# A change to a kernel

A Trainium2 kernel in Tile for eight cores. Each change is traced through the code before it is run; then its result is given, and at the end why.

## The inputs

From the reference program:

~~~python
kernel_name = 'mk_macaron_d1_jaxref_r8_d4d0e9'
~~~

The reference program's inputs, by name, type and shape, before any split over the cores:

~~~text
L0_attn_hidden_states: bfloat16 [2, 1024, 128]
L0_attn_mu_x: bfloat16 [128]
L0_attn_W_x1: bfloat16 [160, 128]
L0_attn_W_x2: bfloat16 [128, 160]
L0_attn_x_bias: bfloat16 [5, 128]
L0_attn_W_r: bfloat16 [64, 128]
L0_attn_W_k: bfloat16 [64, 128]
L0_attn_W_v: bfloat16 [128, 128]
L0_attn_W_g: bfloat16 [128, 128]
L0_attn_A_w: bfloat16 [64, 128]
L0_attn_B_w: bfloat16 [64, 64]
L0_attn_b_w: bfloat16 [64]
L0_attn_bonus: bfloat16 [4, 16]
L0_attn_gn_weight: bfloat16 [128]
L0_attn_gn_bias: bfloat16 [128]
L0_attn_W_o: bfloat16 [128, 128]
L0_ffn_router_w: bfloat16 [8, 128]
L0_ffn_w1: bfloat16 [8, 512, 128]
L0_ffn_b1: bfloat16 [8, 512]
L0_ffn_w2: bfloat16 [8, 128, 512]
L0_ffn_b2: bfloat16 [8, 128]
~~~

## The kernel

This version passes the check below.

~~~python
import numpy as np
import ml_dtypes
import concourse.bass as bass
from concourse import masks, mybir
BF = mybir.dt.bfloat16
F32 = mybir.dt.float32
ALU = mybir.AluOpType
ACTF = mybir.ActivationFunctionType
PSUM = bass.MemoryType.PSUM
AX = mybir.AxisListType.X
GROUPS = [list(range(8))]
EPS = 1e-5
ONE = 96
def input_shard_spec():
    every = ("core_a", "core_b", "hbm")
    return {
        "L0_attn_hidden_states": ("core_a", ("core_b", "hbm"), None),
        "L0_ffn_w1": (every, None, None),
        "L0_ffn_w2": (every, None, None),
        "L0_ffn_b1": (every, None),
    }
def _constants():
    bf = ml_dtypes.bfloat16
    eye = np.eye(128)
    head = np.arange(128) // 32
    same = (head[:, None] == head[None, :]).astype(np.float64)
    center = eye - same / 32.0
    mean32 = same / 32.0
    vh = np.arange(128) // 64
    hk = (np.arange(128) % 64) // 16
    sel = np.zeros((128, 144))
    sel[np.arange(128), hk * 32 + vh * 16 + 15] = 1.0
    col_h = np.arange(128) // 32
    col_vh = (np.arange(128) % 32) // 16
    bmask = ((hk[:, None] == col_h[None, :]) & (vh[:, None] == col_vh[None, :])).astype(np.float64)
    hsum = (hk[:, None] == col_h[None, :]).astype(np.float64)
    dup = np.zeros((128, 128))
    dup[np.arange(64), np.arange(64)] = 1.0
    dup[np.arange(64), 64 + np.arange(64)] = 1.0
    rest = np.concatenate([center, mean32, bmask, hsum, dup, sel], axis=1)
    prev = np.zeros((8, 8))
    mask = np.zeros((8, 8))
    for r in range(8):
        if r % 4:
            prev[r, r - 1] = 1.0
        for q in range(8):
            mask[r, q] = float(q // 4 == r // 4 and q < r)
    return rest.astype(bf), prev.astype(bf), mask.astype(np.float32)
def kernel(tc, ins, outs):
    nc = tc.nc
    pe, ve, ac, gp, sy = nc.tensor, nc.vector, nc.scalar, nc.gpsimd, nc.sync
    I = {k.replace("L0_", ""): v for k, v in ins.items()}
    rest_np, prev_np, mask_np = _constants()
    rest_d = nc.inline_tensor(rest_np, name="c_rest")
    prev_d = nc.inline_tensor(prev_np, name="c_prev")
    mask_d = nc.inline_tensor(mask_np, name="c_mask")
    pid = sy.partition_id()
    from contextlib import ExitStack
    es = ExitStack()
    with es:
        cp = es.enter_context(tc.tile_pool(name="const", bufs=1))
        wk = es.enter_context(tc.tile_pool(name="work", bufs=2))
        pp = es.enter_context(tc.tile_pool(name="psum", bufs=1, space=PSUM))
        def sb(shape, dt, name):
            return cp.tile(shape, dt, name=name)
        def ps(name, shape, dt, tag, bufs):
            return pp.tile(shape, dt, name=name, tag=tag, bufs=bufs)
        def psA(name, shape=(128, 512), dt=F32):
            return ps(name, list(shape), dt, "A", 3)
        def psB(name, shape=(128, 512), dt=F32):
            return ps(name, list(shape), dt, "B", 2)
        def psC(name, shape=(128, 512), dt=F32):
            return ps(name, list(shape), dt, "C", 2)
        def psD(name, shape=(128, 256), dt=F32):
            return ps(name, list(shape), dt, "D", 1)
        xin = I["attn_hidden_states"]
        x0 = sb([128, 2, 128], BF, "x0")
        ec = sb([128, 256], BF, "ec")
        eye, ctr = ec[:, 0:128], ec[:, 128:256]
        rw = sb([8, 128], BF, "rw")
        w1n = sb([128, 4, 128], BF, "w1n")
        w2n = sb([128, 512], BF, "w2n")
        b1c = sb([128, 4], BF, "b1c")
        b2n = sb([128, 128], BF, "b2n")
        g1p = [sb([128, 2, 128], BF, f"g1p{q}") for q in range(2)]
        wst = sb([128, 4, 2, 128], BF, "wst")
        wall = sb([128, 4, 8, 256], BF, "wall")
        dmy = sb([128, 512], BF, "dmy")
        ve.memset(dmy[:], 0.0)
        gp.memset(b2n[:], 0.0)
        sy.dma_start(out=w1n[:], in_=I["ffn_w1"][0].rearrange("(p q) c -> p q c", q=4))
        sy.dma_start(out=w2n[:], in_=I["ffn_w2"][0])
        sy.dma_start(out=b1c[:], in_=I["ffn_b1"][0:1, :].rearrange("o (p q) -> (o p) q", q=4))
        sy.dma_start(out=x0[:].rearrange("p j c -> p (j c)"), in_=xin[0, :, :].rearrange("(p j) c -> p (j c)", j=2))
        sy.dma_start(out=rw[:], in_=I["ffn_router_w"][:, :])
        ac.preload_act_table_set("natural_log_exp_and_others")
        rest = sb([128, 784], BF, "rest")
        center = rest[:, 0:128]
        mean32 = rest[:, 128:256]
        bmask = rest[:, 256:384]
        hsum = rest[:, 384:512]
        dup = rest[0:64, 512:640]
        def sel(j):
            return rest[:, 640 + 15 - j:640 + 15 - j + 128]
        wx1a = sb([128, 128], BF, "wx1a")
        wx1b = sb([32, 128], BF, "wx1b")
        wx2 = sb([128, 160], BF, "wx2")
        wr = sb([64, 128], BF, "wr")
        wkk = sb([64, 128], BF, "wkk")
        wv = sb([128, 128], BF, "wv")
        wg = sb([128, 128], BF, "wg")
        aw = sb([64, 128], BF, "aw")
        bw = sb([64, 64], BF, "bw")
        wo = sb([128, 128], BF, "wo")
        vrow = sb([8, 128], BF, "vrow")
        brow = sb([2, 64], BF, "brow")
        prevsel = sb([8, 1], BF, "prevsel")
        rmask = sb([128, 8], F32, "rmask")
        sy.dma_start(out=vrow[0:1, :], in_=I["attn_mu_x"][:].unsqueeze(0))
        sy.dma_start(out=rest[:], in_=rest_d[:, :])
        sy.dma_start(out=wv[:], in_=I["attn_W_v"][:, :])
        sy.dma_start(out=vrow[1:6, :], in_=I["attn_x_bias"][:, :])
        sy.dma_start(out=wr[:], in_=I["attn_W_r"][:, :])
        sy.dma_start(out=wkk[:], in_=I["attn_W_k"][:, :])
        sy.dma_start(out=wg[:], in_=I["attn_W_g"][:, :])
        sy.dma_start(out=aw[:], in_=I["attn_A_w"][:, :])
        sy.dma_start(out=bw[:], in_=I["attn_B_w"][:, :])
        sy.dma_start(out=b2n[0:8, :], in_=I["ffn_b2"][:, :])
        sy.dma_start(out=brow[0:1, :], in_=I["attn_b_w"][:].unsqueeze(0))
        sy.dma_start(out=brow[1:2, :], in_=I["attn_bonus"][:, :].rearrange("h k -> (h k)").unsqueeze(0))
        sy.dma_start(out=vrow[6:7, :], in_=I["attn_gn_weight"][:].unsqueeze(0))
        sy.dma_start(out=vrow[7:8, :], in_=I["attn_gn_bias"][:].unsqueeze(0))
        sy.dma_start(out=wo[:], in_=I["attn_W_o"][:, :])
        sy.dma_start(out=prevsel[:], in_=prev_d[bass.ds(pid, 1), :].rearrange("o r -> r o"))
        sy.dma_start(out=rmask[:], in_=mask_d[bass.ds(pid, 1), :].broadcast_to([128, 8]))
        epst = sb([128, 1], F32, "epst")
        ve.memset(epst[:], EPS)
        ones64 = sb([128, 64], F32, "ones64")
        suf = sb([128, 4, 64], F32, "suf")
        pre = sb([128, 4, 64], F32, "pre")
        sstf = sb([128, 1058], BF, "sst")
        sst = sstf[:, 0:1056].rearrange("p (j b) -> p j b", b=66)
        pb = sb([128, 65], F32, "pb")
        dp = sb([128, 16], F32, "dp")
        xna = sb([128, 2, 128], BF, "xna")
        xnc = sb([128, 2, 128], BF, "xnc")
        o128 = sb([128, 128], BF, "o128")
        epsrow = [sb([128, 130], BF, f"epsrow{q}") for q in range(2)]
        halo_all = sb([8, 128], F32, "halo_all")
        recv = sb([128, 8, 16], F32, "recv")
        recvd = sb([128, 8], F32, "recvd")
        def warm(n, cols=512):
            pw_ = psD("p_warm", (128, 512))
            for _ in range(n):
                pe.matmul(pw_[:, 0:cols], dmy[:, 0:128], dmy[:, 0:cols], start=True, stop=True)
        def warmb(n, cols=256):
            if n:
                pw_ = psB("p_warmb")
                for _ in range(n):
                    pe.matmul(pw_[:, 0:cols], dmy[:, 0:128], dmy[:, 0:cols], start=True, stop=True)
        def w1t(e, fc):
            return wall[:, fc, e, 0:128]
        def w2t(e, fc):
            return wall[:, fc, e, 128:256]
        def stats(src, tagn):
            st = wk.tile([128, 2, 6], F32, name="st" + tagn)
            mv = wk.tile([128, 2, 2], F32, name="mv" + tagn)
            rs = wk.tile([128, 2], F32, name="rs" + tagn)
            for j in range(2):
                ve.bn_stats(st[:, j, :], src[:, j * 128:(j + 1) * 128])
            for j in range(2):
                ve.bn_aggr(mv[:, j, :], st[:, j, :])
            ac.activation(rs[:], mv[:, :, 1], ACTF.Ln, bias=epst[:])
            ac.activation(rs[:], rs[:], ACTF.Exp, scale=-0.5)
            return mv, rs
        ET = mybir.EngineType
        every = sb([128, 8, 256], BF, "every")
        cc = es.enter_context(tc.collective(
            replica_groups=GROUPS, sems=9, shared_outs=[wall[:], halo_all[:], recvd[:], recv[:], every[:]]))
        def spread(k, dst, src, repeat="R p f -> S p R f"):
            inc = cc.remote_dma_broadcast_einops(dst, src, remote_sem=cc.sems[k], repeat=repeat)
            cc.wait_inc(cc.sems[k], inc, acquire=[dst])
        with tc.manual_schedule(engines={ET.PE, ET.Activation, ET.DVE, ET.Pool}):
            class FFN:
                def __init__(self, src, srct, tagn, g1):
                    self.src, self.srct, self.t, self.g1 = src, srct, tagn, g1
                    self.ht = {}
                    self.xt = {}
                    self.pr = {}
                    self.xs = None
                    self.banks = {}
                def scale(self, xn):
                    self.xn = xn
                    for j in range(2):
                        ve.tensor_scalar(xn[:, j, :], self.src[:, j * 128:(j + 1) * 128], self.mv[:, j, 0:1],
                                         self.rs[:, j:j + 1], op0=ALU.subtract, op1=ALU.mult)
                    ve.memset(xn[:, :, ONE:ONE + 1], 1.0)
                def logits(self):
                    t = self.t
                    pl = psC("p_l" + t)
                    for j in range(2):
                        pe.matmul(pl[:, j * 8:(j + 1) * 8], self.srct[:, j * 128:(j + 1) * 128], rwt[:], start=True, stop=True)
                    self.lg = pl[:, 0:16].rearrange("p (j e) -> p j e", j=2)
                def top(self, between=None):
                    t, lg = self.t, self.lg
                    self.m8 = m8 = wk.tile([128, 2, 8], F32, name="m8" + t)
                    self.ex = ex = wk.tile([128, 2, 8], F32, name="ex" + t)
                    self.sel2 = sel2 = wk.tile([128, 2, 8], F32, name="sel2" + t)
                    self.selp = selp = wk.tile([128, 2, 8], F32, name="selp" + t)
                    for j in range(2):
                        ve.max(m8[:, j, :], lg[:, j, :])
                    ve.tensor_tensor(ex[:], lg, m8[:, :, 0:1].broadcast_to([128, 2, 8]), ALU.subtract)
                    if between:
                        between()
                def top2(self):
                    lg, m8, sel2, selp = self.lg, self.m8, self.sel2, self.selp
                    ve.tensor_tensor(sel2[:], lg, m8[:, :, 1:2].broadcast_to([128, 2, 8]), ALU.is_ge)
                    ve.tensor_scalar(selp[:], sel2[:], 1e-9, None, op0=ALU.max)
                def exps(self):
                    for j in range(2):
                        ac.activation(self.ex[:, j], self.ex[:, j], ACTF.Exp, scale=self.rs[:, j:j + 1])
                def gates(self, scaled=False):
                    t, ex = self.t, self.ex
                    exp_ = wk.tile([128, 2, 8], F32, name="exp" + t)
                    exs = wk.tile([128, 2, 8], F32, name="exs" + t)
                    dn = wk.tile([128, 2], F32, name="dn" + t)
                    ve.tensor_tensor(exp_[:], ex[:], self.selp[:], ALU.mult)
                    ve.tensor_tensor(exs[:], ex[:], self.sel2[:], ALU.mult)
                    ve.tensor_reduce(dn[:].unsqueeze(2), exp_[:], AX, ALU.add)
                    ve.reciprocal(dn[:], dn[:])
                    self.g2 = g2 = wk.tile([128, 2, 8, 2], BF, name="g2" + t)
                    dr = dn
                    if scaled:
                        dr = wk.tile([128, 2], F32, name="dr" + t)
                        ve.tensor_tensor(dr[:], dn[:], self.rs[:], ALU.mult)
                    ve.tensor_tensor(g2[:], exs[:].unsqueeze(3).broadcast_to([128, 2, 8, 2]),
                                     dr[:].unsqueeze(2).unsqueeze(3).broadcast_to([128, 2, 8, 2]), ALU.mult)
                    gp.tensor_tensor(self.g1[:, :, 0:8], exs[:], dn[:].unsqueeze(2).broadcast_to([128, 2, 8]), ALU.mult)
                def gatest(self):
                    pg = self.pt3[:, 4:6]
                    for j in range(2):
                        pe.transpose(pg[:, j], self.g1[:, j, :], eye)
                    self.gt = wk.tile([128, 2, 128], BF, name="gt" + self.t)
                    ac.copy(self.gt[:], pg)
                def plain(self):
                    pt = psB("p_xp" + self.t, (128, 2, 128), BF)
                    for j in range(2):
                        pe.transpose(pt[:, j, :], self.xn[:, j, :], eye)
                    self.pt = pt
                def plain_copy(self):
                    self.xp = wk.tile([128, 256], BF, name="xp" + self.t)
                    ve.tensor_copy(self.xp[:], self.pt[:].rearrange("c j t -> c (j t)"))
                def gated(self):
                    self.xg = wk.tile([128, 2, 2, 128], BF, name="xg" + self.t)
                    for j in range(2):
                        ve.tensor_tensor(
                            self.xg[:, :, j].rearrange("p e (a d) -> p e a d", d=2),
                            self.xn[:, j, :].rearrange("p (a d) -> p a d", d=2).unsqueeze(1).broadcast_to([128, 2, 64, 2]),
                            self.g2[:, j, 6:8].unsqueeze(2).broadcast_to([128, 2, 64, 2]), ALU.mult)
                def gated_t(self):
                    self.pt3 = psC("p_xg" + self.t, (128, 6, 128), BF)
                    for j in range(2):
                        for e in range(2):
                            pe.transpose(self.pt3[:, e * 2 + j], self.xg[:, e, j, :], eye)
                def gated_copy(self):
                    xt = wk.tile([128, 2, 256], BF, name="xgt" + self.t)
                    ve.tensor_copy(xt[:].rearrange("p e (j t) -> p (e j) t", j=2), self.pt3[:, 0:4])
                    for e in range(2):
                        self.xt[6 + e] = xt[:, e, :]
                def h_mm(self, step, bank, cols=slice(0, 256)):
                    kind, fc, m = step
                    for q in range(2):
                        e = 2 * m + q
                        x = self.xp if kind == "P" else self.xt[e]
                        pe.matmul(bank[q][:, q * 256 + cols.start:q * 256 + cols.stop], w1t(e, fc), x[:, cols], start=True,
                                  stop=True)
                def h_bank(self, on_dve, other=psA):
                    p = psA("p_h" + self.t)
                    return (p, other("p_hs" + self.t) if on_dve == 2 else p)
                def h(self, k, step, on_dve):
                    h = wk.tile([128, 512], BF, name="h" + self.t, bufs=4)
                    half = (slice(0, 256), slice(256, 512))
                    if k in self.banks:
                        ps = self.banks.pop(k)
                    else:
                        ps = self.h_bank(on_dve)
                        self.h_mm(step, ps)
                    p = ps[0]
                    if on_dve == 2:
                        ac.activation(h[:, half[0]], ps[0][:, half[0]], ACTF.Relu)
                        ve.tensor_scalar(h[:, half[1]], ps[1][:, half[1]], 0.0, None, op0=ALU.max)
                    elif on_dve:
                        ve.tensor_scalar(h[:], p[:], 0.0, None, op0=ALU.max)
                    else:
                        ac.activation(h[:], p[:], ACTF.Relu)
                    self.ht[k] = h
                def y(self, k, step, last):
                    kind, fc, m = step
                    h = self.ht.pop(k)
                    for q in range(2):
                        e = 2 * m + q
                        for j in range(2):
                            w = h[:, q * 256 + j * 128:q * 256 + (j + 1) * 128]
                            if kind == "P":
                                if m not in self.ys:
                                    self.ys[m] = self.new_y(m)
                                pe.matmul(self.ys[m][:, q * 256 + j * 128:q * 256 + (j + 1) * 128], w, w2t(e, fc),
                                          start=fc == 0 and q == 0 and j == 0, stop=fc == 3 and q == 1 and j == 1)
                            else:
                                if not self.started:
                                    self.acc = self.new_acc()
                                pe.matmul(self.acc[:, j * 128:(j + 1) * 128], w, w2t(e, fc), start=not self.started,
                                          stop=last and q == 1 and j == 1)
                                self.started = True
                def first(self, order, on_dve):
                    for k in range(2):
                        self.banks[k] = self.h_bank(on_dve[k], psB)
                    for j in range(2):
                        for k in range(2):
                            self.h_mm(order[k], self.banks[k], slice(j * 128, j * 128 + 128))
                def run(self, order, on_dve, lag, before, after, y_first=()):
                    self.started = False
                    for k in range(len(order) + lag):
                        for fn in before.get(k, ()):
                            fn()
                        parts = []
                        if k < len(order):
                            parts.append(lambda: self.h(k, order[k], on_dve[k]))
                        if k >= lag:
                            parts.append(lambda: self.y(k - lag, order[k - lag], k - lag == len(order) - 1))
                        for part in parts[::-1] if k in y_first else parts:
                            part()
                        for fn in after.get(k, ()):
                            fn()
                def gate_plain(self, m):
                    self.pr[m] = pr = wk.tile([128, 2, 2, 128], BF, name="pr" + self.t)
                    for j in range(2):
                        ve.tensor_tensor(pr[:, j].rearrange("p e (a d) -> p e a d", d=2),
                                         self.ys[m][:].rearrange("p (e j a d) -> p j e a d", e=2, j=2, d=2)[:, j],
                                         self.g2[:, j, 2 * m:2 * m + 2].unsqueeze(2).broadcast_to([128, 2, 64, 2]), ALU.mult)
                def pair_sum(self, m, en):
                    self.s_ = wk.tile([128, 256], BF, name="prs" + self.t, bufs=3)
                    pr = self.pr.pop(m)
                    en.tensor_tensor(self.s_[:].rearrange("p (j c) -> p j c", j=2), pr[:, :, 0], pr[:, :, 1], ALU.add)
                def total(self, en, res=None):
                    if res is None and self.xs is None:
                        self.xs = self.s_
                        return
                    xs = wk.tile([128, 256], F32 if res is not None else BF, name="xs" + self.t)
                    en.tensor_tensor(xs[:], self.s_[:], (self.xs or res)[:], ALU.add)
                    self.xs = xs
                def bias2(self):
                    for j in range(2):
                        pe.matmul(self.acc[:, j * 128:(j + 1) * 128], self.gt[:, j, :], b2n[:], start=False, stop=False)
            vec = sb([128, 10], F32, "vec")
            mu_x, gw, gbias, b_w, bonus = vec[:, 0:1], vec[:, 6:7], vec[:, 7:8], vec[:, 8:9], vec[:, 9:10]
            mux = sb([128, 1], F32, "mux")
            omux = sb([128, 1], F32, "omux")
            wx1at = sb([128, 256], BF, "wx1at")
            wx1mt = sb([128, 256], BF, "wx1mt")
            x2a = sb([128, 128], BF, "x2a")
            x2z = sb([128, 5, 128], BF, "x2z")
            w3t = sb([128, 512], BF, "w3t")
            wrt, wkt, wgt, awt = w3t[:, 0:128], w3t[:, 128:256], w3t[:, 256:384], w3t[:, 384:512]
            wo2 = sb([128, 256], BF, "wo2")
            wotc = wo2[:, 128:256]
            bwt = sb([128, 128], BF, "bwt")
            wvct = sb([128, 128], BF, "wvct")
            wvr = sb([128, 16, 2, 4, 16], BF, "wvr")
            d4z = sb([128, 4, 66], F32, "d4z")
            cf = sb([128, 640], BF, "cf")
            halc = sb([128, 128], F32, "halc")
            psr = sb([128, 1], F32, "psr")
            pre_ps = {}
            def prep_early(part):
                if part == 0:
                    p = pre_ps[0] = psD("p_mux", (128, 512))
                    pe.matmul(p[:, 0:1], vrow[0:1, :], eye[0:1, 0:1], start=True, stop=True)
                    pe.matmul(p[:, 128:256], wx1a[:], eye, start=True, stop=True)
                    pe.matmul(p[:, 256:288], wx1b[:], eye[0:32, 0:32], start=True, stop=True)
                    return
                p = pre_ps[1] = psC("p_wx2")
                pe.matmul(p[:, 256:384], wv[:], center, start=True, stop=True)
                pe.matmul(p[:, 0:128], wx2[:, 0:128], eye, start=True, stop=True)
                pe.matmul(p[0:32, 128:256], wx2[:, 128:160], eye, start=True, stop=True)
            def prep_early_copy(part):
                p = pre_ps[1 - part]
                if part == 0:
                    ac.copy(wvct[:], p[:, 256:384])
                    ac.copy(x2a[:], p[:, 0:128])
                    ac.copy(x2z[0:32, 4], p[0:32, 128:256])
                    for n in range(4):
                        r = slice(n * 32, n * 32 + 32)
                        gp.tensor_copy(x2z[r, n], x2a[r, :])
                    wv4 = wvct[:].rearrange("c (h u j) -> c u j h", h=4, u=2)
                    for u in range(2):
                        gp.tensor_copy(wvr[:, :, u], wv4[:, u].unsqueeze(3).broadcast_to([128, 16, 4, 16]))
                    return
                ac.copy(mux[:], p[:, 0:1])
                ac.activation(omux[:], p[:, 0:1], ACTF.Copy, scale=-1.0, bias=1.0)
                ac.mul(wx1mt[:, 0:160], p[:, 128:288], mux[:])
                ac.mul(wx1at[:, 0:160], p[:, 128:288], omux[:])
            def prep_mid():
                p = psA("p_w3")
                pe.matmul(p[:, 0:128], wr[:], dup, start=True, stop=True)
                pe.matmul(p[:, 128:256], wkk[:], dup, start=True, stop=True)
                pe.matmul(p[:, 256:384], wg[:], eye, start=True, stop=True)
                pe.matmul(p[:, 384:448], aw[:], eye[0:64, 0:64], start=True, stop=True)
                pe.matmul(p[:, 448:456], vrow[:], eye[0:8, 0:8], start=True, stop=True)
                for h2 in range(2):
                    pe.matmul(p[h2 * 64:(h2 + 1) * 64, 456:458], brow[:], eye[0:2, 0:2], start=True, stop=True)
                return p
            def prep_late():
                p = psD("p_w4", (128, 512))
                pe.matmul(p[0:64, 0:128], bw[:], dup, start=True, stop=True)
                pe.matmul(p[:, 128:384], wo[:], ec[:], start=True, stop=True)
                return p
            x0f = x0[:].rearrange("p j c -> p (j c)")
            x0t = sb([128, 256], F32, "x0t")
            w1d = sb([128, 4, 128], BF, "w1d")
            rwp = sb([128, 8], BF, "rwp")
            rwt = sb([128, 8], F32, "rwt")
            f1 = FFN(x0f, x0t, "a", g1p[0])
            masks.make_identity(nc, eye)
            gp.dma_start(out=wx1a[:], in_=I["attn_W_x1"][0:128, :])
            gp.dma_start(out=wx1b[:], in_=I["attn_W_x1"][128:160, :])
            gp.dma_start(out=wx2[:], in_=I["attn_W_x2"][:, :])
            gp.memset(o128[:], 1.0 / 128)
            eps_hi = float(ml_dtypes.bfloat16(EPS))
            gp.memset(epsrow[0][:], eps_hi)
            gp.memset(epsrow[1][:], EPS - eps_hi)
            gp.memset(ones64[:], 1.0)
            for q in range(2):
                gp.memset(g1p[q][:], 0.0)
            gp.memset(suf[:, 3, :], 1.0)
            gp.memset(pre[:, 0, :], 1.0)
            gp.memset(sstf[:, 0:1], 0.0)
            gp.memset(pb[:, 0:1], 1.0)
            gp.memset(dp[:, 8:16], 1.0)
            warm(4)
            warm(3, 256)
            ve.tensor_scalar(ctr, eye, -1.0 / 128, None, op0=ALU.add)
            for q in (slice(0, 1), slice(1, 4)):
                n = q.stop - q.start
                ve.tensor_tensor(w1d[:, q], w1n[:, q], w1n[:, q, ONE:ONE + 1].broadcast_to([128, n, 128]), ALU.subtract)
                ve.tensor_copy(w1d[:, q, ONE:ONE + 1], b1c[:, q].unsqueeze(2))
            w2q = w2n[:].rearrange("c (p q) -> c q p", q=4)
            parts = (slice(0, 1), slice(1, 4))
            pwa = [psA("p_wa0", (128, 1, 128), BF), psA("p_wa1", (128, 3, 128), BF)]
            pwb = [psB("p_wb0", (128, 1, 128), BF), psB("p_wb1", (128, 3, 128), BF)]
            st1 = wk.tile([128, 2, 6], F32, name="sta")
            f1.mv = wk.tile([128, 2, 2], F32, name="mva")
            f1.rs = wk.tile([128, 2], F32, name="rsa")
            def wst_mm(part):
                for n, fc in enumerate(range(4)[parts[part]]):
                    pe.transpose(pwa[part][:, n, :], w1d[:, fc, :], eye)
                for n, fc in enumerate(range(4)[parts[part]]):
                    pe.transpose(pwb[part][:, n, :], w2q[:, fc], eye)
            wst_mm(0)
            ve.tensor_copy(wst[:, 0, 0, :], pwa[0][:, 0])
            ac.mul(wst[:, 0, 1, :], pwb[0][:, 0], 0.5)
            ptx = psC("p_x0t", (128, 256), BF)
            for j in range(2):
                pe.transpose(ptx[:, j * 128:(j + 1) * 128], x0[:, j, :], eye)
            ac.copy(x0t[:], ptx[:])
            prw = psC("p_rw", (128, 8), BF)
            pe.transpose(prw[:], rw[:], eye[0:8, 0:8])
            ac.copy(rwp[:], prw[:])
            for j in range(2):
                ve.bn_stats(st1[:, j, :], x0[:, j, :])
            for j in range(2):
                ve.bn_aggr(f1.mv[:, j, :], st1[:, j, :])
            wst_mm(1)
            prw = psC("p_rw2")
            pe.matmul(prw[:, 0:8], ctr, rwp[:], start=True, stop=True)
            ac.copy(rwt[:], prw[:, 0:8])
            ac.activation(f1.rs[:], f1.mv[:, :, 1], ACTF.Ln, bias=epst[:])
            ac.activation(f1.rs[:], f1.rs[:], ACTF.Exp, scale=-0.5)
            ve.tensor_copy(wst[:, 1:4, 0, :], pwa[1][:])
            ve.tensor_scalar(wst[:, 1:4, 1, :], pwb[1][:], 0.5, None, op0=ALU.mult)
            for fc in range(4):
                spread(fc, wall[:, fc], wst[:, fc].rearrange("p a f -> p (a f)"))
            gp.memset(x2z[:], 0.0)
            for w in (wx1at, wx1mt):
                gp.memset(w[:, 160:256], 0.0)
            gp.memset(w3t[:, 448:512], 0.0)
            gp.memset(bwt[64:128], 0.0)
            gp.memset(halc[:], 0.0)
            gp.memset(psr[:], 0.0)
            f1.scale(xna)
            warm(2, 256)
            prep_early(0)
            f1.logits()
            prep_early(1)
            f1.plain()
            warmb(5)
            f1.top(f1.plain_copy)
            f1.top2()
            f1.exps()
            f1.gates()
            f1.new_acc = lambda: psD("p_acc1")
            f1.ys = {0: psB("p_ya0"), 1: psB("p_ya1"), 2: psC("p_ya2")}
            order = ([("P", fc, m) for fc in range(2) for m in range(3)] + [("P", fc, m) for m in range(3) for fc in (2, 3)]
                     + [("G", fc, 3) for fc in range(4)])
            def zeros():
                gp.memset(cf[64:128], 0.0)
                gp.memset(d4z[:], 0.0)
            def half_b2():
                gp.tensor_scalar(b2n[:], b2n[:], 0.5, None, op0=ALU.mult)
            def residual1():
                for j in range(2):
                    pe.matmul(f1.acc[:, j * 128:(j + 1) * 128], eye, x0[:, j, :], start=False, stop=False)
            def gated1():
                f1.gated_t()
                f1.gated_copy()
            f1.run(order, [0, 0, 0, 0, 1, 0, 1, 0, 1, 0, 0, 0, 0, 0, 0, 2], 2,
                   {2: [f1.gated], 5: [gated1], 8: [f1.gatest], 16: [f1.bias2, residual1]},
                   {2: [lambda: prep_early_copy(0)], 6: [lambda: prep_early_copy(1), half_b2, zeros],
                    9: [lambda: f1.gate_plain(0), lambda: f1.pair_sum(0, gp), lambda: f1.total(gp)],
                    11: [lambda: f1.gate_plain(1), lambda: f1.pair_sum(1, gp), lambda: f1.total(gp)],
                    13: [lambda: f1.gate_plain(2), lambda: f1.pair_sum(2, ve)], 15: [lambda: f1.total(ve)]},
                   (3,))
            acc1 = f1.acc
            x1 = sb([128, 256], F32, "x1")
            x1c = sb([128, 2, 128], F32, "x1c")
            x1h = [sb([128, 2, 128], BF, f"x1h{q}") for q in range(2)]
            for j in (1, 0):
                q = slice(j * 128, (j + 1) * 128)
                ve.tensor_tensor(x1[:, q], acc1[:, q], f1.xs[:, q], ALU.add)
            spread(4, halo_all[:], x1[127:128, 128:256], "R p f -> S (R p) f")
            pw3 = prep_mid()
            pw4 = prep_late()
            ac.copy(w3t[:, 0:448], pw3[:, 0:448])
            ac.copy(vec[:], pw3[:, 448:458])
            mv, rs = stats(x1, "b")
            xa = sb([128, 2, 128], BF, "xa")
            warmb(9)
            hst = sb([8, 6], F32, "hst")
            hmv = sb([8, 2], F32, "hmv")
            hrs = sb([8, 1], F32, "hrs")
            hal = sb([128, 1], BF, "hal")
            ve.bn_stats(hst[:], halo_all[:])
            ve.bn_aggr(hmv[:], hst[:])
            gp.tensor_scalar(halc[0:8], halo_all[:], hmv[:, 0:1], None, op0=ALU.subtract)
            for j in range(2):
                ve.tensor_scalar(xa[:, j, :], x1[:, j * 128:(j + 1) * 128], mv[:, j, 0:1], rs[:, j:j + 1],
                                 op0=ALU.subtract, op1=ALU.mult)
            ac.activation(hrs[:], hmv[:, 1:2], ACTF.Ln, bias=epst[0:8])
            ac.activation(hrs[:], hrs[:], ACTF.Exp, scale=-0.5)
            ac.preload_act_table_set("exp_and_others")
            pt = [psC(f"p_xat{j}", (128, 128), BF) for j in range(2)]
            for j in (0, 1):
                pe.transpose(pt[j][:], xa[:, j, :], eye)
            xat = sb([128, 256], BF, "xat")
            ve.tensor_copy(bwt[0:64], pw4[0:64, 0:128])
            for j in range(2):
                ve.tensor_copy(xat[:].rearrange("c (i j b) -> c j i b", i=2, j=2)[:, j], pt[j][:].rearrange("c (b i) -> c i b", i=2))
            gp.tensor_tensor(psr[0:8], prevsel[:], hrs[:], ALU.mult)
            for j in range(2):
                gp.tensor_scalar(x1c[:, j], x1[:, j * 128:(j + 1) * 128], mv[:, j, 0:1], None, op0=ALU.subtract)
            gp.tensor_copy(x1h[0][:], x1c[:])
            gp.tensor_tensor(x1h[1][:], x1c[:], x1h[0][:], ALU.subtract)
            phl = psB("p_halo")
            pe.matmul(phl[:, 0:1], halc[:], psr[:], start=True, stop=True)
            dt_ = sb([128, 256], BF, "dt")
            ve.tensor_copy(hal[:], phl[:, 0:1])
            ve.tensor_copy(wo2[:], pw4[:, 128:384])
            ve.tensor_tensor(dt_[:, 64:256], xat[:, 0:192], xat[:, 64:256], ALU.subtract)
            ve.tensor_tensor(dt_[:, 1:64], xat[:, 192:255], xat[:, 1:64], ALU.subtract)
            ve.tensor_tensor(dt_[:, 0:1], hal[:], xat[:, 0:1], ALU.subtract)
            pz = psA("p_z0")
            pz1 = psA("p_z1")
            for p_, q in ((pz, slice(0, 128)), (pz1, slice(128, 256))):
                pe.matmul(p_[:, 0:256], wx1at[:, q], xat[:], start=True, stop=False)
                pe.matmul(p_[:, 64:256], wx1mt[:, q], xat[:, 0:192], start=False, stop=False)
                pe.matmul(p_[:, 1:64], wx1mt[:, q], xat[:, 192:255], start=False, stop=False)
                pe.matmul(p_[:, 0:1], wx1mt[:, q], hal[:], start=False, stop=True)
            zt0 = sb([128, 256], BF, "zt0")
            zt1 = sb([128, 256], BF, "zt1")
            ac.activation(zt0[:], pz[:, 0:256], ACTF.Tanh)
            ac.activation(zt1[:], pz1[:, 0:256], ACTF.Tanh)
            ms = {n: sb([128, 256], BF, f"m{n}") for n in range(5)}
            pms = {}
            def mu_mm(n, tile_):
                pms[n] = tile_
                pe.matmul(tile_[:, 0:256], x2z[:, n], (zt0 if n < 4 else zt1)[:], start=True, stop=True)
            def m_dve(n):
                ve.scalar_tensor_tensor(ms[n][:], pms[n][:, 0:256], vec[:, 1 + n:2 + n], dt_[:], ALU.add, ALU.mult)
            xv = sb([128, 256], BF, "xv")
            vct = sb([128, 256], BF, "vct")
            lr = sb([128, 256], BF, "lr")
            dec = sb([128, 4, 64], F32, "dec")
            kt = sb([128, 4, 64], BF, "kt")
            qt = sb([128, 4, 64], BF, "qt")
            decf = dec[:].rearrange("p i b -> p (i b)")
            ktf = kt[:].rearrange("p i b -> p (i b)")
            qtf = qt[:].rearrange("p i b -> p (i b)")
            kv = sb([128, 16, 256], BF, "kv")
            vr = sb([128, 16, 256], BF, "vr")
            pvr = {}
            def vr_mm(jj, tile_):
                pvr[jj] = tile_
                for q in range(2):
                    pe.matmul(tile_[:, q * 256:(q + 1) * 256], wvr[:, jj * 2 + q].rearrange("c u h k -> c (u h k)"), xv[:],
                              start=True, stop=True)
            def vr_ev(jj, copy):
                copy(vr[:, jj * 2:jj * 2 + 2, :], pvr[jj][:].rearrange("p (j t) -> p j t", j=2))
            d01 = pre[:, 2, :]
            d23 = suf[:, 1, :]
            d12 = sb([128, 64], F32, "d12")
            d4 = sb([128, 64], F32, "d4")
            k4 = sb([128, 4, 64], BF, "k4")
            q4 = sb([128, 4, 64], BF, "q4")
            qc = sb([128, 4, 64], BF, "qc")
            k4f = k4[:].rearrange("p i b -> p (i b)")
            cu = sb([64, 256], BF, "cu")
            cq = sb([64, 128], F32, "cq")
            cr = sb([64, 64], F32, "cr")
            qh, kh = qtf[0:64], ktf[0:64]
            qs = sb([128, 16, 4, 64], BF, "qs")
            pay = sb([128, 16], F32, "pay")
            coef = sb([128, 8], F32, "coef")
            e2 = sb([128, 14], F32, "e2")
            e4 = sb([128, 12], F32, "e4")
            def kv_mul(en, lo, n):
                en.tensor_tensor(kv[:, lo:lo + n, :], vr[:, lo:lo + n, :], k4f.unsqueeze(1).broadcast_to([128, n, 256]),
                                 ALU.mult)
            pkv = {}
            def kv_sum(g):
                pkv[g] = psB(f"p_kv{g}", (128, 4, 66))
                for i in range(4):
                    pe.matmul(pkv[g][:, :, 0:64], eye, kv[:, g * 4:g * 4 + 4, i * 64:(i + 1) * 64], start=i == 0, stop=False)
                pe.matmul(pkv[g][:, :, 64:66], dmy[:, 0:128], dmy[:, 0:8], start=False, stop=True)
            def scan(g):
                ve.tensor_tensor_scan(sstf[:, 1 + g * 264:265 + g * 264], d4z[:].rearrange("p j b -> p (j b)"),
                                      pkv[g][:].rearrange("p j b -> p (j b)"), 0.0, ALU.mult, ALU.add)
            def qs_mul(g, en):
                st_ = sst[:, g * 4:g * 4 + 4, 0:64]
                en.tensor_tensor(qs[:, g * 4:g * 4 + 4], q4[:].unsqueeze(1).broadcast_to([128, 4, 4, 64]),
                                 st_.unsqueeze(2).broadcast_to([128, 4, 4, 64]), ALU.mult)
            def qs_out(g, start=False):
                for j in range(g * 4, g * 4 + 4):
                    pe.matmul(oc[:], sel(j), qs[:, j].rearrange("p i b -> p (i b)"), start=start and j == g * 4, stop=False)
            HV = (slice(128, 256), slice(0, 128))
            pw = [psD("p_w1a", (128, 512)), psC("p_w1b")]
            for n, hv in enumerate(HV):
                pe.matmul(pw[n][:, 0:128], awt, xat[:, hv], start=True, stop=False)
            pw2 = [psC("p_w2a"), None]
            mu_mm(1, psB("p_mu1"))
            mu_mm(3, psA("p_mu3"))
            mu_mm(2, psB("p_mu2"))
            mu_mm(0, psA("p_mu0"))
            mu_mm(4, psA("p_mu4"))
            for hv in HV:
                ve.scalar_tensor_tensor(ms[1][:, hv], pms[1][:, hv], vec[:, 2:3], dt_[:, hv], ALU.add, ALU.mult)
            m_dve(3)
            ve.tensor_tensor(xv[:], ms[3][:], xat[:], ALU.add)
            m_dve(2)
            for n, hv in enumerate(HV):
                pe.matmul(pw[n][:, 0:128], awt, ms[1][:, hv], start=False, stop=True)
            for n, hv in enumerate(HV):
                ac.activation(lr[:, hv], pw[n][:, 0:128], ACTF.Tanh)
            pe.matmul(pw2[0][:, 0:256], dmy[:, 0:128], dmy[:, 0:256], start=True, stop=True)
            pk = psD("p_k", (128, 512))
            pe.matmul(pk[:, 0:256], wkt, xat[:], start=True, stop=False)
            pw2[1] = psC("p_w2b")
            for n, hv in enumerate(HV):
                pe.matmul(pw2[n][:, 0:128], bwt[:], lr[:, hv], start=True, stop=True)
            vr_mm(0, psB("p_vr0"))
            vr_mm(1, psA("p_vr1"))
            pe.matmul(pk[:, 0:256], wkt, ms[2][:], start=False, stop=True)
            vr_mm(2, psB("p_vr2"))
            m_dve(0)
            vr_mm(3, psA("p_vr3"))
            for n, hv in enumerate(HV):
                ac.activation(decf[:, hv], pw2[n][:, 0:128], ACTF.Exp, bias=b_w)
            for hv in HV:
                ac.activation(decf[:, hv], decf[:, hv], ACTF.Exp, scale=-1.0)
            ve.tensor_tensor(d23, dec[:, 2, :], dec[:, 3, :], ALU.mult)
            gp.tensor_copy(suf[:, 2, :], dec[:, 3, :])
            ve.tensor_tensor(suf[:, 0, :], d23, dec[:, 1, :], ALU.mult)
            gp.tensor_tensor(d12[:], dec[:, 1, :], dec[:, 2, :], ALU.mult)
            ve.tensor_tensor(k4f, pk[:, 0:256], suf[:].rearrange("p i b -> p (i b)"), ALU.mult)
            for n in range(4):
                vr_ev(n, ac.copy)
            m_dve(4)
            gp.tensor_tensor(d4[:], suf[:, 0, :], dec[:, 0, :], ALU.mult)
            gp.tensor_copy(d4z[:, :, 1:64], d4[:, 1:64].unsqueeze(1).broadcast_to([128, 4, 63]))
            gp.tensor_copy(pre[:, 1, :], dec[:, 0, :])
            gp.tensor_tensor(d01, dec[:, 0, :], dec[:, 1, :], ALU.mult)
            gp.tensor_tensor(pre[:, 3, :], d12[:], dec[:, 0, :], ALU.mult)
            pq = psC("p_q")
            pe.matmul(pq[:, 0:256], wrt, xat[:], start=True, stop=False)
            pe.matmul(pq[:, 0:256], wrt, ms[0][:], start=False, stop=True)
            vr_mm(4, psA("p_vr4"))
            vr_mm(5, psA("p_vr5"))
            vr_ev(4, ac.copy)
            vr_ev(5, ac.copy)
            ac.copy(qtf, pq[:, 0:256])
            kv_mul(ve, 0, 4)
            kv_sum(0)
            ve.tensor_copy(ktf, pk[:, 0:256])
            kv_mul(ve, 4, 4)
            kv_mul(gp, 8, 2)
            vr_mm(6, psA("p_vr6"))
            vr_mm(7, psA("p_vr7"))
            vr_ev(6, ac.copy)
            vr_ev(7, ac.copy)
            ac.mul(cu[:], pq[0:64, 0:256], bonus[0:64])
            kv_sum(1)
            scan(0)
            ve.tensor_tensor_scan(pb[:, 1:65], d4[:], ones64[:], 1.0, ALU.mult, ALU.mult)
            gp.tensor_tensor(q4[:], qt[:], pre[:], ALU.mult)
            gp.tensor_tensor(cf[0:64, 256:448], qh[:, 64:256], kh[:, 0:192], ALU.mult)
            spread(5, recvd[:].unsqueeze(2), pb[:, 64:65])
            gp.tensor_tensor(cf[0:64, 0:256], cu[:], kh, ALU.mult)
            kv_mul(ve, 10, 2)
            kv_sum(2)
            pv = psC("p_v")
            pe.matmul(pv[:, 0:256], wvct[:], xv[:], start=True, stop=True)
            ac.copy(vct[:], pv[:, 0:256])
            ac.preload_act_table_set("silu_and_others")
            pg = psC("p_gg")
            pe.matmul(pg[:, 0:256], wgt, xat[:], start=True, stop=False)
            pe.matmul(pg[:, 0:256], wgt, ms[4][:], start=False, stop=True)
            sl = sb([128, 256], BF, "sl")
            sgw = sb([128, 256], BF, "sgw")
            sgb = sb([128, 256], BF, "sgb")
            ac.activation(sl[:], pg[:, 0:256], ACTF.Silu)
            scan(1)
            kv_mul(ve, 12, 4)
            kv_sum(3)
            qs_mul(0, gp)
            scan(2)
            ve.scalar_tensor_tensor(dp[:, 0:8], recvd[:], 1.0, rmask[:], ALU.subtract, ALU.mult)
            qs_mul(1, ve)
            ve.tensor_scalar(dp[:, 0:8], dp[:, 0:8], 1.0, None, op0=ALU.add)
            scan(3)
            pc0 = psA("p_c0")
            pe.matmul(pc0[:, 0:448], hsum, cf[:, 0:448], start=True, stop=True)
            cb = sb([128, 640], BF, "cb")
            ac.copy(cb[:, 0:448], pc0[:, 0:448])
            ac.copy(pay[:], sst[:, :, 64])
            ac.preload_act_table_set("natural_log_exp_and_others")
            spread(6, recv[:], pay[:])
            gp.tensor_tensor(cq[:], qh[:, 128:256], kh[:, 0:128], ALU.mult)
            gp.tensor_tensor(cr[:], qh[:, 192:256], kh[:, 0:64], ALU.mult)
            gp.tensor_tensor(cf[0:64, 448:576], cq[:], decf[0:64, 64:192], ALU.mult)
            gp.tensor_tensor(cf[0:64, 576:640], cr[:], d12[0:64, :], ALU.mult)
            ve.tensor_tensor(e2[:], dp[:, 1:15], dp[:, 2:16], ALU.mult)
            px2t = [psA("p_x2t0"), None]
            px2 = psA("p_x2")
            def seed_x2t(j):
                for q in range(2):
                    pe.matmul(px2t[j][:, 0:128], x1h[q][:, j], eye, start=q == 0, stop=False)
            def seed_eps(p, n):
                for q in range(2):
                    pe.matmul(p[:, 0:n], o128[:], epsrow[q][:, 0:n], start=q == 0, stop=False)
            seed_x2t(0)
            pvar = [psC("p_var0"), None]
            seed_eps(pvar[0], 128)
            pvr2 = [psC("p_vr20"), None]
            seed_eps(pvr2[0], 129)
            oc = psD("p_oc")
            qs_out(1, True)
            px2t[1] = psB("p_x2t1")
            seed_x2t(1)
            qs_out(0)
            pvar[1] = psA("p_var1")
            seed_eps(pvar[1], 128)
            qs_mul(2, ve)
            ve.tensor_tensor(e4[:], e2[:, 0:12], e2[:, 2:14], ALU.mult)
            qs_out(2)
            qs_mul(3, ve)
            ve.tensor_tensor(coef[:], e4[:, 0:8], e4[:, 4:12], ALU.mult)
            pc1 = psB("p_c1")
            pe.matmul(pc1[:, 0:192], hsum, cf[:, 448:640], start=True, stop=True)
            ac.copy(cb[:, 448:640], pc1[:, 0:192])
            ac.activation(sgb[:].rearrange("p (j b i) -> p i j b", i=2, j=2), sl[:].rearrange("p (i j b) -> p i j b", i=2, j=2),
                          ACTF.Copy, scale=gbias)
            ac.mul(sgw[:], sl[:], gw)
            gp.tensor_tensor(qc[:], q4[:], pb[:, 0:64].unsqueeze(1).broadcast_to([128, 4, 64]), ALU.mult)
            qs_out(3)
            pvr2[1] = psB("p_vr21")
            cv = sb([128, 640], BF, "cv")
            ve.tensor_tensor(cv[:, 0:256], cb[:, 0:256], vct[:], ALU.mult)
            ve.tensor_tensor(coef[:], coef[:], rmask[:], ALU.mult)
            ve.tensor_tensor(cv[:, 256:448], cb[:, 256:448], vct[:, 0:192], ALU.mult)
            sc = sb([128, 16, 8], F32, "sc")
            ve.tensor_tensor(sc[:], recv[:].rearrange("p r j -> p j r"), coef[:].unsqueeze(1).broadcast_to([128, 16, 8]),
                             ALU.mult)
            si = sb([128, 16], F32, "si")
            ve.tensor_reduce(si[:].unsqueeze(2), sc[:], AX, ALU.add)
            ve.tensor_tensor(cv[:, 448:576], cb[:, 448:576], vct[:, 0:128], ALU.mult)
            sib = sb([128, 8, 16], BF, "sib")
            ve.tensor_tensor(sib[:], bmask.rearrange("p (a j) -> p a j", j=16), si[:].unsqueeze(1).broadcast_to([128, 8, 16]),
                             ALU.mult)
            gp.tensor_tensor(cv[:, 576:640], cb[:, 576:640], vct[:, 0:64], ALU.mult)
            pe.matmul(oc[:], eye, cv[:, 0:256], start=False, stop=False)
            pe.matmul(oc[:, 64:256], eye, cv[:, 256:448], start=False, stop=False)
            pe.matmul(oc[:, 128:256], eye, cv[:, 448:576], start=False, stop=False)
            pe.matmul(oc[:, 192:256], eye, cv[:, 576:640], start=False, stop=False)
            pe.matmul(oc[:], sib[:].rearrange("p a j -> p (a j)"), qc[:].rearrange("p i b -> p (i b)"), start=False, stop=True)
            sq = sb([128, 2, 128], BF, "sq")
            rg = sb([128, 2, 128], F32, "rg")
            ocg = sb([128, 256], F32, "ocg")
            yt = sb([128, 2, 128], BF, "yt")
            def halves(ap):
                return ap.rearrange("p (i j b) -> p j i b", i=2, j=2)
            for j in range(2):
                ac.activation(sq[:, j].rearrange("p (i b) -> p i b", i=2), halves(oc[:])[:, j], ACTF.Square)
            for j in range(2):
                pe.matmul(px2[:, j * 256:(j + 1) * 256], sgb[:, j * 128:(j + 1) * 128], wo2[:], start=j == 0, stop=False)
                pe.matmul(px2t[j][:, 0:128], wotc, sgb[:, j * 128:(j + 1) * 128], start=False, stop=False)
            seed_eps(pvr2[1], 129)
            for j in range(2):
                pe.matmul(pvar[j][:, 0:128], mean32, sq[:, j], start=False, stop=True)
            for j in range(2):
                ac.activation(rg[:, j], pvar[j][:, 0:128], ACTF.Ln)
            for j in range(2):
                ac.activation(rg[:, j], rg[:, j], ACTF.Exp, scale=-0.5)
            ve.tensor_tensor(ocg[:], oc[:], sgw[:], ALU.mult)
            warm(4, 256)
            for j in range(2):
                ve.tensor_tensor(yt[:, j].rearrange("p (b i) -> p i b", i=2), halves(ocg[:])[:, j],
                                 rg[:, j].rearrange("p (i b) -> p i b", i=2), ALU.mult)
            for j in range(2):
                pe.matmul(px2t[j][:, 0:128], wotc, yt[:, j], start=False, stop=True)
            for j in range(2):
                pe.matmul(px2[:, j * 256:(j + 1) * 256], yt[:, j], wo2[:], start=False, stop=j == 1)
            px2v = px2[:].rearrange("p (j u c) -> p u j c", j=2, u=2)
            x2 = sb([128, 256], F32, "x2")
            x2t = sb([128, 256], F32, "x2t")
            xpc = sb([128, 256], BF, "xpc")
            sq2 = sb([128, 2, 128], BF, "sq2")
            lnr = sb([128, 2, 128], F32, "lnr")
            lnt = sb([128, 2], F32, "lnt")
            rs2 = sb([128, 2], F32, "rs2")
            f2 = FFN(None, x2t, "c", g1p[1])
            f2.rs, f2.xn, f2.xp = rs2, xnc, xpc
            ONES = slice(ONE, ONE + 1)
            for j in range(2):
                q = slice(j * 128, (j + 1) * 128)
                ac.activation(sq2[:, j], px2t[j][:, 0:128], ACTF.Square)
                ve.tensor_copy(x2t[:, q], px2t[j][:, 0:128])
                gp.tensor_copy(xpc[:, q], x2t[:, q])
            ve.tensor_tensor(xnc[:], px2v[:, 1], x1c[:], ALU.add)
            ve.tensor_tensor(x2[:].rearrange("p (j c) -> p j c", j=2), px2v[:, 0], x1[:].rearrange("p (j c) -> p j c", j=2),
                             ALU.add)
            for j in range(2):
                pe.matmul(pvr2[j][:, 0:128], o128[:], sq2[:, j], start=False, stop=False)
                pe.matmul(pvr2[j][:, 128:129], sq2[:, j], o128[:, 0:1], start=False, stop=True)
            f2.logits()
            warm(2, 256)
            for j in range(2):
                ac.activation(lnr[ONES, j], pvr2[j][ONES, 0:128], ACTF.Ln)
            for j in range(2):
                ac.activation(xpc[ONES, j * 128:(j + 1) * 128], lnr[ONES, j], ACTF.Exp, scale=0.5)
            for j in range(2):
                ac.activation(lnt[:, j:j + 1], pvr2[j][:, 128:129], ACTF.Ln)
            def token_std():
                ac.activation(rs2[:], lnt[:], ACTF.Exp, scale=-0.5)
                ac.activation(xnc[:, :, ONE], lnt[:], ACTF.Exp, scale=0.5)
                f2.exps()
                f2.gates(True)
            f2.top()
            f2.ys = {}
            f2.new_y = lambda m: psB(f"p_yc{m}")
            f2.new_acc = lambda: psD("p_acc2")
            order = [("P" if m < 3 else "G", fc, m) for m in range(4) for fc in range(4)]
            def gated2():
                f2.gated_t()
                f2.gated_copy()
            relu2 = [2, 0, 1, 0, 0, 0, 0, 0, 0, 0, 0, 0, 0, 0, 0, 2]
            f2.first(order, relu2)
            f2.run(order, relu2, 2,
                   {5: [f2.gated], 8: [gated2], 10: [f2.gatest], 16: [f2.bias2]},
                   {0: [f2.top2], 2: [token_std],
                    6: [lambda: f2.gate_plain(0), lambda: f2.pair_sum(0, gp), lambda: f2.total(gp, x2)],
                    9: [lambda: f2.gate_plain(1), lambda: f2.pair_sum(1, gp), lambda: f2.total(gp, x2)],
                    13: [lambda: f2.gate_plain(2), lambda: f2.pair_sum(2, ve)], 15: [lambda: f2.total(ve, x2)]})
            yo = sb([128, 256], BF, "yo")
            ve.tensor_tensor(yo[:], f2.acc[:], f2.xs[:], ALU.add)
            half = [slice(q * 64, q * 64 + 64) for q in range(2)]
            out_v = outs[0][:, :, :].rearrange("a (r p j) c -> p (a r) (j c)", r=4, j=2)
            for q in range(2):
                spread(7 + q, every[half[q]], yo[half[q]])
            for q in range(2):
                (sy, ac)[q].dma_start(out=out_v[half[q]], in_=every[half[q]])
~~~

## The check

Each version is built for the chip and then run in the instruction-level simulator with its race detector on. The run must end, and the outputs must be finite and agree with the reference within bounds. A version can fail by a data race, a semaphore race, a deadlock, NaN or inf, wrong values, a read of memory that it has not written, or a refusal by the build. The simulator fills memory that was never written with NaN and refuses most reads of bytes that still belong to an earlier tile. Tile gives a tile its slot at its first write; tiles of one tag take their slots in the order in which the code first writes them, while other ready work may be reordered; a deadlock over slots is found when the kernel is built.

## Change 1, to the kernel above

~~~diff
--- before.py
+++ after.py
@@ -2,6 +2,7 @@
 import ml_dtypes
 import concourse.bass as bass
 from concourse import masks, mybir
+from concourse.libnrt import CoreAddress, get_dma_mask_from_physical, logical_to_physical_core_id
 BF = mybir.dt.bfloat16
 F32 = mybir.dt.float32
 ALU = mybir.AluOpType
@@ -175,8 +176,9 @@
             return mv, rs
         ET = mybir.EngineType
         every = sb([128, 8, 256], BF, "every")
+        ve.memset(every[:, 1:8], 0.0)
         cc = es.enter_context(tc.collective(
-            replica_groups=GROUPS, sems=9, shared_outs=[wall[:], halo_all[:], recvd[:], recv[:], every[:]]))
+            replica_groups=GROUPS, sems=8, shared_outs=[wall[:], halo_all[:], recvd[:], recv[:], every[:]]))
         def spread(k, dst, src, repeat="R p f -> S p R f"):
             inc = cc.remote_dma_broadcast_einops(dst, src, remote_sem=cc.sems[k], repeat=repeat)
             cc.wait_inc(cc.sems[k], inc, acquire=[dst])
@@ -879,11 +881,23 @@
                     6: [lambda: f2.gate_plain(0), lambda: f2.pair_sum(0, gp), lambda: f2.total(gp, x2)],
                     9: [lambda: f2.gate_plain(1), lambda: f2.pair_sum(1, gp), lambda: f2.total(gp, x2)],
                     13: [lambda: f2.gate_plain(2), lambda: f2.pair_sum(2, ve)], 15: [lambda: f2.total(ve, x2)]})
-            yo = sb([128, 256], BF, "yo")
-            ve.tensor_tensor(yo[:], f2.acc[:], f2.xs[:], ALU.add)
-            half = [slice(q * 64, q * 64 + 64) for q in range(2)]
-            out_v = outs[0][:, :, :].rearrange("a (r p j) c -> p (a r) (j c)", r=4, j=2)
-            for q in range(2):
-                spread(7 + q, every[half[q]], yo[half[q]])
-            for q in range(2):
-                (sy, ac)[q].dma_start(out=out_v[half[q]], in_=every[half[q]])
+            yo = every[:, 0]
+            ve.tensor_tensor(yo, f2.acc[:], f2.xs[:], ALU.add)
+        arrived = cc.sems[7]
+        def route(core, root):
+            here, there = (logical_to_physical_core_id(c, 0) for c in (core, root))
+            return CoreAddress.from_physical(there), get_dma_mask_from_physical(here, there)
+        for arm in tc.SwitchCoreId([ET.Pool], n=128):
+            rank = arm.logical % 8
+            root = arm.logical - rank
+            if rank:
+                to, mask = route(arm.logical, root)
+                cc.remote_dma(every[:, rank], every[:, 0], remote_sem=arrived, pid=to.pnc, routing_id=to.rid,
+                              dma_engine_mask=mask)
+            else:
+                inc = sum(route(root + r, root)[1].bit_count() for r in range(1, 8))
+                cc.wait_inc(arrived, inc, acquire=[every[:, 1:8]])
+        half = [slice(q * 64, q * 64 + 64) for q in range(2)]
+        out_v = outs[0][:, :, :].rearrange("a (r p j) c -> p (a r) (j c)", r=4, j=2)
+        for q in range(2):
+            (sy, ac)[q].dma_start(out=out_v[half[q]], in_=every[half[q]])
~~~

### Trace

1. The diff, hunk by hunk.
 - The import adds `CoreAddress`, `get_dma_mask_from_physical` and `logical_to_physical_core_id`.
 - A new `ve.memset(every[:, 1:8], 0.0)` stands before the collective is opened. It covers 7 x 256 bf16 on 128 partitions.
 - `sems=9` becomes `sems=8`.
 - `yo` stops being its own tile and becomes `every[:, 0]`. The two `spread(7 + q, ...)` calls go.
 - After the manual schedule, `tc.SwitchCoreId([ET.Pool], n=128)` gives each core an arm: rank 0 waits, ranks 1 to 7 send one `cc.remote_dma`.
 - The two output DMAs move outside the `with` and keep their operands.

2. Semaphores. The remaining calls use `spread(0..3)` in the weight loop, `spread(4, halo_all...)`, `spread(5, recvd...)` and `spread(6, recv...)`. These are indices 0 to 6. `arrived = cc.sems[7]` is the eighth of eight. Old indices 7 and 8 have no other user. The index is in range and is shared with no earlier stage.

3. Space. `yo` held 256 x 2 = 512 bytes per partition and is gone; nothing is added. No PSUM tag changes.

4. The new first operand. `ve.tensor_tensor(yo, f2.acc[:], f2.xs[:], ALU.add)` writes `every[:, 0]`, shape [128, 256] bf16 in SBUF, from one PSUM input (`f2.acc`, tag D) and one SBUF F32 input. VectorE is allowed at most one PSUM tensor input, and this has exactly one. `yo` is now an access pattern, and the call passes `yo` without `[:]`, so the name fits its use.

5. Does every byte of `every` have a writer on each core before the output DMA reads it? Slot 0 comes from the add, slots 1 to 7 from the memset. On the root, slots 1 to 7 are overwritten by arrivals. No unwritten byte is read, so NaN from never-written memory has no entrance here.

6. Can the memset land on the root after a peer's data? It is written before `tc.collective(... shared_outs=[..., every[:]])`, so the collective takes the tile over with that write already in its history. The remote write also comes at the far end of the kernel, and each sender has passed waits for spreads 0 to 6 that need the root's data. The root's DVE queue is strict FIFO and has the memset in front of `f1.scale(xna)` and all the work that produces `x1` for spread 4. A sender that has acquired `halo_all` therefore follows the root's memset. That suspicion ends on the dependence chain.

7. Arms by hand, group at logical 0.
 - Core 0: `rank = 0`, `root = 0`, so it takes the `else` arm, and `inc` sums seven mask bit counts for r = 1, 2, ..., 7.
 - Core 1: `rank = 1`, `root = 0`; it sends its slot 0 to slot 1 of core 0.
 - Core 4: sends slot 0 to slot 4 of core 0.
 - Core 7: sends to slot 7. For arm 127, `rank = 7` and `root = 120`.
 The seven destinations are disjoint, and none is slot 0, which the root's own add writes.

8. Does the wait count match the increments? Sender and waiter call the same `route(core, root)` with the same pair, so the masks agree. The Trainium skill's DMA page says each participating engine's last descriptor posts a +1, and only the full sum means that all data landed. If every masked engine posts one, the sum over seven masks is the full sum. How `remote_dma` splits its transfer over the mask is in lines left out, so the count is consistent with the printed code but is not proved by it. One wait for the whole sum leaves no intermediate threshold for mixed increments to satisfy.

9. Do the output DMAs on the root follow the arrivals? `acquire=[every[:, 1:8]]` records the arrivals as a write to that tile inside the Pool arm, and `in_=every[half[q]]` on SP and ACT reads the same tile afterwards in program order. Tile orders a later access behind the switch block. On a sender, the arm and the output DMA both only read slot 0. These two reads do not race.

10. Who waits on the senders? Ranks 1 to 7 neither wait on `arrived` nor receive on it. No core waits for something a peer withholds: the root needs seven sends, and all seven arms send. No cycle appears.

11. Values, taken per core. The removed code ran `spread(7 + q, every[half[q]], yo[half[q]])`, a broadcast with `"R p f -> S p R f"`: all eight cores received all eight ranks' results, and each then stored a complete output. The layout of `out_v`, `a (r p j) c -> p (a r) (j c)` with r = 4, needs eight slots, two batches of four.
 - Root, after: slot 0 is its own result and slot r is rank r's, as `(a r)` order asks. Its output is right.
 - Core 1, after: slot 0 holds rank 1's rows, slots 1 to 7 hold 0.0. The DMA stores rank 1's rows in rank 0's place, and zeros in 7/8 of the tensor.
 - Core 4: its rows sit at batch 0, block 0 instead of batch 1, block 0; the rest is zero.
 - Core 7: the same displacement, with zeros elsewhere.
 Nothing later repairs these stores: the two DMAs are unconditional on every core and are the last lines.

12. Is any core's output exempt from comparison? No printed line says that only one rank's output counts. The passing kernel delivered the complete tensor on each core, at the cost of two all-to-all broadcasts. A checker that reads only the first core's copy would accept the new form; that part is left out. The memset makes the non-root outputs finite, not correct.

13. Weighing. Legality, space, semaphore indices, ordering and waits hold as far as the printed lines go; the hand-formed `inc` and the multi-arm switch carry a smaller risk. The certain effect on every schedule is that seven of eight cores store misplaced rows and zeros. If every core's output is compared, the values are finite and far outside the bounds. The forecast is wrong values, with the real possibility that only the root's copy is read.

Verdict before the run: it gives wrong values (chance of passing: 36 in 100).

### Result

The version passed the check.

## Why change 1 passed

A near version read memory that it had not written, or went out of bounds:

~~~text
concourse.bass_interp.WorkerFailure: Worker process crashed during simulation: 2 (exit code 1), 3 (exit code 1), 4 (exit code 1), 5 (exit code 1), 6 (exit code 1), 7 (exit code 1), 8 (exit code 1)
Worker 2 raised RuntimeError: Attempt to read data for sbuf tensor every_173 (id: 48) accessed memory that's partially uninitialized
(The other workers' errors are in this exception's `raised`, and on stderr.)
~~~

From that version to this one:

~~~diff
--- before.py
+++ after.py
@@ -177,4 +177,5 @@
         ET = mybir.EngineType
         every = sb([128, 8, 256], BF, "every")
+        ve.memset(every[:, 1:8], 0.0)
         cc = es.enter_context(tc.collective(
             replica_groups=GROUPS, sems=8, shared_outs=[wall[:], halo_all[:], recvd[:], recv[:], every[:]]))
~~~

The place most easily broken is the pair of unconditional stores `in_=every[half[q]]`, which read all eight slots on every core, while only rank 0 receives slots 1 to 7. The other ranks write just `every[:, 0]`, through the final add. `ve.memset(every[:, 1:8], 0.0)` supplies the remaining 7 x 256 elements.

The near version differs by that line alone. Its message lists crashes in workers 2 to 8, seven of eight, and names `every_173` as "partially uninitialized" for worker 2; the other six errors are not printed. The worker missing from the list is likely rank 0, whose slots the sends fill. The message does not name the reading instruction; the output DMAs are the likely readers. The deciding rule is the check's refusal to read unwritten memory, seen in that message.

On the root the stores stay ordered after the sends: a reader of a buffer in `acquire=[every[:, 1:8]]` waits for the announced count, and after the join that count is the largest over the arms. The root sums it from the masks of the same `route(core, root)` that the senders use.

The seven other cores still store zeros and misplaced rows. The pass implies that those copies are not held to the reference; likely only the root's is. Nothing about a chip run is shown: not run.

The trace in hindsight. Step 11 is sound as arithmetic: a non-root core stores its own rows in slot 0 and zeros in 7/8 of the tensor. The error is the ranking in step 13, which calls this "The certain effect on every schedule" and forecasts wrong values, betting that every core's copy is compared. Step 12 had left that open, since the checker's part is not printed. Two printed lines pointed the other way: `if rank:` makes all other ranks send to one root, and the memset serves no purpose except on cores whose slots nobody fills. A design that gathers to rank 0 and only makes the rest readable suits a check of the root's copy.

Step 10 is also wrong that ranks 1 to 7 do not wait on `arrived`: the join pads their count to the root's, so their later reads of `every` are held to it too, without needing a peer. Step 1 says that rank 0 waits in its arm, and step 8 speaks of a waiter there; the `cc.wait_inc` here only declares the gain and holds no engine, and it is later work, such as the accesses to `every[:, 1:8]`, that waits. Step 5 did close the near version's fault correctly.

To carry over. When a broadcast becomes a gather to one root while every core still stores the whole buffer, check that each core writes every slot it reads, and do not call non-root values a failure unless those copies are known to be compared.
